# A change to a kernel

A Trainium2 kernel in raw Bass. Each change is traced through the code before it is run; then its result is given, and at the end why.

## The kernel

This version passes the check below. Parts that the changes do not touch are left out, as marked.

~~~python
from contextlib import ExitStack
import concourse.bass as bass
from concourse import mybir
F32 = mybir.dt.float32
F32R = mybir.dt.float32r
BF16 = mybir.dt.bfloat16
F16 = mybir.dt.float16
ALU = mybir.AluOpType
ACT = mybir.ActivationFunctionType
AX_X = mybir.AxisListType.X
P = 128
HEADS = 16
EPS = 1e-5
def gated_cross_attention_block(nc, x, ctx, g_xattn, g_ffn, Wq, Wk, Wv, Wo, W1, b1, W2, b2, out):
    B, S, D = x.shape
    NK = ctx.shape[1]
    FF = W1.shape[0]
    DH = D // HEADS
    KT = D // P
    HH = P // DH
    FT = FF // P
    BLK = 512
    NB = B * S // BLK
    BPB = S // BLK
    SUB = BLK // P
    HK = HH * NK
    TH = -(-HK // P)
    NT = KT * TH
    ROWS = [min(P, HK - t * P) for t in range(TH)]
    VH = DH + 1
    HEADS_OF = [(t * P // NK, (t * P + ROWS[t] - 1) // NK + 1) for t in range(TH)]
    NMX = SUB * KT * 2
    MAX_AFTER = [[0, 0, 2], [2, 2, 2], [2, 2, 2], [1, 1, 0]]
    assert sum(map(sum, MAX_AFTER)) == NMX and FT == 2 * SUB
    assert BPB == 2 and NB >= 4 and HK % 2 == 0 and NT % 2 == 0 and FT % 2 == 0
    x_v = x.rearrange("b t d -> (b t) d").rearrange("(n p s) d -> n p (s d)", p=P, s=SUB)
    out_v = out.rearrange("b t d -> (b t) d").rearrange("(n p s) d -> n p (s d)", p=P, s=SUB)
    with ExitStack() as stack:
        def sb(name, shape, dt=F32):
            return stack.enter_context(nc.sbuf_tensor(name, shape, dt))
# ... lines 41 to 45 left out
        turn = [psum("turn0"), psum("turn1")]
        mxb = [psum("mxb0"), psum("mxb1")]
        o_ps = psum("o_ps")
        y_ps = psum("y_ps")
        ybank = [y_ps, o_ps]
# ... lines 51 to 53 left out
        kmask = sb("kmask", [P, HH])
        vmask = sb("vmask", [P, TH, HH])
        headsel = sb("headsel", [2 * HEADS, KT, HK], BF16)
        keysel = sb("keysel", [NK, HK], F16)
        neg_half = sb("neg_half", [P, SUB])
        Wk_s = sb("Wk_s", [P, KT, D])
        Wv_s = sb("Wv_s", [P, KT, D])
        Wq_s = sb("Wq_s", [P, KT, D])
        Wo_s = sb("Wo_s", [P, KT, D])
        Wq_hi, Wq_lo = sb("Wq_hi", [P, KT, D], F32R), sb("Wq_lo", [P, KT, D], F32R)
        Wo_hi, Wo_lo = sb("Wo_hi", [P, KT, D], F32R), sb("Wo_lo", [P, KT, D], F32R)
        W1T = sb("W1T", [P, KT, FF], F32R)
        W2T = sb("W2T", [P, FT, D], F32R)
        b1_r = sb("b1_r", [FT, P])
        b1_s = sb("b1_s", [P, FT])
        b2_s = sb("b2_s", [P, D])
        b2_g = sb("b2_g", [P, D])
        gates = sb("gates", [P, 2])
        tg = sb("tg", [P, 2])
        wabs = sb("wabs", [P, 2, FT])
# ... lines 74 to 76 left out
        ctx_s = sb("ctx_s", [NK, D])
        ctxT = sb("ctxT", [P, KT, NK])
        K_f = sb("K_f", [P, KT, HK])
        K_hi, K_lo = sb("K_hi", [P, KT, HK], F32R), sb("K_lo", [P, KT, HK], F32R)
        Vn = sb("Vn", [NK, 2, D], F16)
        V_s = sb("V_s", [P, TH, 2, KT, HH, VH], F16)
        xb = [sb(f"xb{i}", [P, SUB, D]) for i in range(2)]
        xr = sb("xr", [P, SUB, D])
# ... lines 85 to 90 stand in the diff
        nm = sb("nm", [P, SUB, HEADS])
        nmb = sb("nmb", [P, SUB, 2 * HEADS], BF16)
        nmT = sb("nmT", [2 * HEADS, BLK], BF16)
        PR = NT // 2
        probs = sb("probs", [P, PR, BLK])
        p_hi, p_lo = sb("p_hi", [P, NT, BLK], F16), sb("p_lo", [P, NT, BLK], F16)
        rz = [sb(f"rz{i}", [P, HEADS]) for i in range(2)]
        o_s = sb("o_s", [P, SUB, D])
        oT_hi, oT_lo = xT_hi, xT_lo
        x2 = sb("x2", [P, SUB, D])
        x2T_hi, x2T_lo = sb("x2T_hi", [P, KT, BLK], F32R), sb("x2T_lo", [P, KT, BLK], F32R)
        h_f = sb("h_f", [P, FT, BLK])
        w12 = h_f[:, :, :].rearrange("p f n -> p (f n)")
        W1_s = w12[:, 0:FT * D].rearrange("p (f n) -> p f n", n=D)
        W2_s = w12[:, FT * D:].rearrange("p (k n) -> p k n", n=FF)
        h_hi, h_lo = sb("h_hi", [P, FT, BLK], F32R), sb("h_lo", [P, FT, BLK], F32R)
        y = [sb(f"y{i}", [P, SUB, D]) for i in range(2)]
# ... lines 108 to 113 left out
        pool_chain = sem("pool_chain")
        ones_set = sem("ones_set")
        tg_set, b2_set = sem("tg_set"), sem("b2_set")
        wq_hi_set, wq_lo_set, wo_hi_set, wo_lo_set = (sem(f"{w}_set") for w in ("wq_hi", "wq_lo", "wo_hi", "wo_lo"))
        wabs_set, wsum_done, thr_step = sem("wabs_set"), sem("wsum_done"), sem("thr_step")
        tneg_set, tern_set = sem("tneg_set"), sem("tern_set")
        wt_done, wt_set = sem("wt_done"), sem("wt_set")
        ctxT_done, ctxT_set, kT_done, k_masked, k_hi_set, k_lo_set = (
# ... lines 122 to 130 stand in the diff
        nmT_done, nmT_set = sem("nmT_done"), sem("nmT_set")
        s_done, exp_done, p_hi_set, p_lo_set, pv_done, rz_set, o_set = (
            sem(s) for s in ("s_done", "exp_done", "p_hi_set", "p_lo_set", "pv_done", "rz_set", "o_set"))
        oT_done, oT_hi_set, oT_lo_set = sem("oT_done"), sem("oT_hi_set"), sem("oT_lo_set")
        wo_done, x2_set, y_base = sem("wo_done"), sem("x2_set"), sem("y_base")
        x2T_done, x2T_hi_set, x2T_lo_set = sem("x2T_done"), sem("x2T_hi_set"), sem("x2T_lo_set")
        f1_done, gelu_done, h_hi_set, h_lo_set, f2_done, y_set = (
            sem(s) for s in ("f1_done", "gelu_done", "h_hi_set", "h_lo_set", "f2_done", "y_set"))
        y_free = [sem(f"y_free{i}") for i in range(2)]
        N_CONST = 15
# ... lines 141 to 150 left out
        def _(sp):
            sp.dma_start(xb[0][:, :, :], x_v[0].rearrange("p (s d) -> p s d", s=SUB)).then_inc(in_x[0], 16)
            sp.dma_start(ctx_s[:, :], ctx[0]).then_inc(in_ctx, 16)
            for w, w_s, w_in in ((Wq, Wq_s, in_wq), (Wk, Wk_s, in_wk), (Wv, Wv_s, in_wv), (Wo, Wo_s, in_wo)):
                sp.dma_start(w_s[:, :, :], w.rearrange("(k p) n -> p k n", p=P)).then_inc(w_in, 16)
            sp.dma_start(gates[:, 0:1], g_xattn.partition_broadcast(P)).then_inc(in_g, 16)
            sp.dma_start(gates[:, 1:2], g_ffn.partition_broadcast(P)).then_inc(in_g, 16)
            sp.dma_start(b2_s[:, :], b2.partition_broadcast(P)).then_inc(in_b2, 16)
            sp.dma_start(b1_r[:, :], b1.rearrange("(f p) -> f p", p=P)).then_inc(in_b1, 16)
            sp.dma_start(xb[1][:, :, :], x_v[1].rearrange("p (s d) -> p s d", s=SUB)).then_inc(in_x[1], 16)
            sp.dma_start(W1_s[:, :, :], W1.rearrange("(f p) n -> p f n", p=P)).then_inc(in_w1, 16)
# ... lines 162 to 167 stand in the diff
                                 ).then_inc(in_x[1 - par], 16)
                if b and batch is not None:
                    sp.wait_ge(ctxT_done, batch)
                    sp.dma_start(ctx_s[:, :], ctx[batch]).then_inc(in_ctx, 16)
                if b and c:
                    sp.wait_ge(x2_set, SUB * n)
# ... lines 174 to 176 left out
            for par in range(2):
                sp.wait_ge(y_free[par], 16 * (NB // 2 + 1))
        @block.gpsimd
        def _(pool):
            done = [0]
            def chain(ins):
                done[0] += 1
                ins.then_inc(pool_chain, 1)
                return done[0]
            def band(t, pattern, width):
                pool.wait_ge(pool_chain, chain(nc.gpsimd.affine_select(
# ... lines 188 to 196 left out
            pool.wait_ge(pool_chain, chain(nc.gpsimd.memset(ident[:, :], 0.0)))
            diagonal(ident[:, :], [[1, P]], 0)
            chain(nc.gpsimd.memset(neg_half[:, :], -0.5))
            for i in range(2):
                nc.gpsimd.memset(y[i][:, 0, 0:1], 0.0).then_inc(y_free[i], 16)
            pool.wait_ge(pool_chain, chain(nc.gpsimd.memset(kmask[:, :], 1.0)))
            band(kmask[:, :], [[DH, HH]], DH)
            def inverse_deviation(which, blk):
# ... lines 205 to 210 stand in the diff
                nc.gpsimd.tensor_tensor(Wq_lo[:, :, :], Wq_s[:, :, :], Wq_hi[:, :, :].bitcast(F32), ALU.subtract
                                        ).then_inc(wq_lo_set, 1)
                pool.wait_ge(pool_chain, chain(nc.gpsimd.memset(vmask[:, :, :], 1.0)))
                pool.wait_ge(pool_chain, chain(nc.gpsimd.affine_select(
                    out=vmask[:, :, :], in_=vmask[:, :, :], pattern=[[P, TH], [-NK, HH]], compare_op=ALU.is_ge,
                    fill=0.0, base=0, channel_multiplier=1)))
                chain(nc.gpsimd.affine_select(
                    out=vmask[:, :, :], in_=vmask[:, :, :], pattern=[[-P, TH], [NK, HH]], compare_op=ALU.is_ge,
                    fill=0.0, base=NK - 1, channel_multiplier=-1))
                sel = headsel[:, :, :].rearrange("r k (h m) -> r k h m", h=HH)
                pool.wait_ge(pool_chain, chain(nc.gpsimd.memset(sel, 0.0)))
                pool.wait_ge(pool_chain, diagonal(sel, [[HH, KT], [1, HH], [0, NK]], 0))
                diagonal(sel, [[HH, KT], [1, HH], [0, NK]], HEADS)
                chain(nc.gpsimd.tensor_copy(ident_b[:, :], ident[:, :]))
                by_key = keysel[:, :].rearrange("r (h m) -> r h m", h=HH)
                pool.wait_ge(pool_chain, chain(nc.gpsimd.memset(by_key, 0.0)))
                diagonal(by_key, [[0, HH], [1, NK]], 0)
                assert done[0] == N_CONST, done
                pool.wait_ge(wo_hi_set, 1)
                nc.gpsimd.tensor_tensor(Wo_lo[:, :, :], Wo_s[:, :, :], Wo_hi[:, :, :].bitcast(F32), ALU.subtract
                                        ).then_inc(wo_lo_set, 1)
                pool.wait_ge(in_b2, 16)
                pool.wait_ge(tg_set, 1)
# ... lines 234 to 239 stand in the diff
                if first:
                    prepare()
                if b:
                    for t in range(NT):
                        pool.wait_ge(p_hi_set, NT * n + t + 1)
# ... lines 245 to 254 stand in the diff
                if b:
                    inverse_deviation(1, n)
                    if second:
                        pool.wait_ge(b2_set, 1)
                    if c:
                        pool.wait_ge(y_free[par], 16 * (own + 1))
                    nc.gpsimd.tensor_tensor(y[par][:, :, :], x2[:, :, :],
                                            b2_g[:, :].unsqueeze(1).broadcast_to([P, SUB, D]), ALU.add
                                            ).then_inc(y_base, 1)
            steps(pool, step)
        @block.scalar
# ... lines 266 to 277 stand in the diff
                        act.wait_ge(s_done, NT * n + t + 1)
                        if c or t >= PR:
                            act.wait_ge(p_lo_set, NT * n + t - PR + 1)
                        nc.scalar.activation(probs[:rows, t % PR, :], ring[t % 2][:rows, :], ACT.Exp
                                             ).then_inc(exp_done, 1)
                def high_part(dst, bank, blk, done, hi_set, h):
                    act.wait_ge(done, KT * blk + h + 1)
                    copy(dst[:, h, :], bank[h][:, :], hi_set)
                def gelu(f):
                    act.wait_ge(f1_done, FT * (n - 1) + f + 1)
                    nc.scalar.activation(h_f[:, f, :], ring[f % 2][:, :], ACT.Gelu, bias=b1_s[:, f:f + 1]
                                         ).then_inc(gelu_done, 1)
                if b:
                    scores(0, 2)
                if c:
                    high_part(x2T_hi, mxb, n - 1, x2T_done, x2T_hi_set, 0)
                if b:
                    scores(2, 3)
# ... lines 296 to 312 stand in the diff
                            act.wait_ge(mx_done, NMX * (n + 1))
                        high_part(qT_hi, turn, n + 1, q_done, q_hi_set, h)
                if first:
                    act.wait_ge(in_wo, 16)
                    copy(Wo_hi[:, :, :], Wo_s[:, :, :], wo_hi_set)
                if c:
                    for f in range(FT):
                        gelu(f)
                if b:
                    if a:
# ... lines 323 to 328 stand in the diff
                                  ).then_inc(y_free[1 - par], 16)
                if second:
                    for g in range(4 * KT):
                        act.wait_ge(wt_done, g + 1)
                        dst = W1T[:, g // 2 % KT, g % 2 * 512:g % 2 * 512 + 512] if g < 2 * KT else (
                            W2T[:, :, :].rearrange("p (q f) (k d) -> p k q f d", q=2, k=KT)[:, (g - 2 * KT) // 2, g % 2])
                        src = ring[g % 2][:, :]
                        if g >= 2 * KT:
                            src = src.rearrange("p (f d) -> p f d", d=P)
                        copy(dst, src, wt_set)
                    act.wait_ge(wt_done, 4 * KT + 1)
                    copy(b1_s[:, :], ring[0][:, 0:FT], wt_set)
            steps(act, step)
# ... lines 342 to 348 stand in the diff
                even, odd = stats[which][:, :, 0:3], stats[which][:, :, 3:6]
                nc.vector.tensor_tensor(diff, even[:, :, 1], odd[:, :, 1], ALU.subtract).then_inc(half_set[which], 1)
                nc.vector.tensor_tensor(total, even[:, :, 1], odd[:, :, 1], ALU.add).then_inc(half_set[which], 1)
# ... lines 352 to 369 stand in the diff
                                        ).then_inc(lo_set, 1)
            nc.vector.memset(ones[:, :], 1.0).then_inc(ones_set, 1)
# ... lines 372 to 377 stand in the diff
                        dve.wait_ge(vn_done, batch)
                    nc.vector.tensor_copy(ctxT[:, :, :], mxb[0][:, 0:KT * P].rearrange("p (k c) -> p k c", k=KT)[:, :, 0:NK]
                                          ).then_inc(ctxT_set, 1)
                def keys():
                    dve.wait_ge(kT_done, batch + 1)
                    if first:
                        dve.wait_ge(pool_chain, 6)
                    for k in range(KT):
                        src = mxb[1][:, k * P:k * P + NK].unsqueeze(1).broadcast_to([P, HH, NK])
                        msk = kmask[:, :].unsqueeze(2).broadcast_to([P, HH, NK])
                        nc.vector.tensor_tensor(K_f[:, k, :].rearrange("p (h m) -> p h m", h=HH), src, msk, ALU.mult
                                                ).then_inc(k_masked, 1)
                def keys_high():
                    if b:
                        dve.wait_ge(s_done, NT * (n + 1))
                    dve.wait_ge(k_masked, KT * (batch + 1))
                    nc.vector.tensor_copy(K_hi[:, :, :], K_f[:, :, :]).then_inc(k_hi_set, 1)
                def keys_low():
                    dve.wait_ge(k_hi_set, batch + 1)
# ... lines 397 to 423 stand in the diff
                    rows = ROWS[t % TH]
                    dve.wait_ge(exp_done, NT * n + t + 1)
                    if t == 0 and c:
                        dve.wait_ge(pv_done, SUB * n)
                    nc.vector.tensor_copy(p_hi[:rows, t, :], probs[:rows, t % PR, :]).then_inc(p_hi_set, 1)
# ... lines 429 to 434 stand in the diff
                    nc.vector.reciprocal(rz[s % 2][:, :], o_v[:, :, DH]).then_inc(rz_set, 1)
                    dve.wait_ge(rz_set, SUB * n + s + 1)
                    nc.vector.tensor_tensor(
                        o_s[:, s, :].rearrange("p (h d) -> p h d", h=HEADS), o_v[:, :, 0:DH],
                        rz[s % 2][:, :].unsqueeze(2).broadcast_to([P, HEADS, DH]), ALU.mult).then_inc(o_set, 1)
                def maxima(g):
                    s, hh = divmod(g, 2 * KT)
                    dve.wait_ge(mx_done, NMX * (n + 1) + g + 1)
                    nc.vector.tensor_reduce(nm[:, s, hh * (HH // 2):(hh + 1) * (HH // 2)],
                                            mxb[g % 2][:, 0:HK // 2].rearrange("p (h m) -> p h m", m=NK), AX_X, ALU.max,
                                            negate=True).then_inc(mx_red, 1)
                def max_parts():
# ... lines 447 to 449 left out
                    nc.vector.tensor_tensor(nmb[:, :, HEADS:], nm[:, :, :], nmb[:, :, 0:HEADS], ALU.subtract
                                            ).then_inc(nm_set, 1)
                def residual(s):
# ... lines 453 to 455 left out
                    if c and s == 0:
                        dve.wait_ge(xn_set[1], SUB * n)
                        dve.wait_ge(y_base, n)
                    nc.vector.scalar_tensor_tensor(x2[:, s, :], ybank[s % 2][:, 0:D], tg[:, 0:1], xr[:, s, :],
                                                   ALU.mult, ALU.add).then_inc(x2_set, 1)
                def mlp_out(s):
                    dve.wait_ge(f2_done, SUB * (n - 1) + s + 1)
                    dve.wait_ge(y_base, n)
                    yv = y[1 - par][:, s, :]
                    nc.vector.scalar_tensor_tensor(yv, ybank[s % 2][:, 0:D], tg[:, 1:2], yv, ALU.mult, ALU.add
                                                   ).then_inc(y_set, 1)
                def weight_sizes():
# ... lines 468 to 471 left out
                    nc.vector.tensor_reduce(wabs[:, 1, :], W2_s[:, :, :].rearrange("p k (c d) -> p (k c) d", d=D),
                                            AX_X, ALU.add, apply_absolute_value=True).then_inc(wabs_set, 1)
                def thresholds():
                    dve.wait_ge(wsum_done, 1)
                    nc.vector.tensor_reduce(wsum[:, :], y_ps[:, 0:2 * FT].rearrange("p (w f) -> p w f", w=2),
                                            AX_X, ALU.add).then_inc(thr_step, 1)
                    dve.wait_ge(thr_step, 1)
                    nc.vector.tensor_scalar(wscale[:, :], wsum[:, :], 1.0 / (D * FF), 1e-8, ALU.mult, ALU.max
                                            ).then_inc(thr_step, 1)
                    dve.wait_ge(thr_step, 2)
                    for i, sign in enumerate((0.5, -0.5)):
                        nc.vector.tensor_scalar(thr[:, i, :], wscale[:, :], sign, None, ALU.mult).then_inc(thr_step, 1)
                    dve.wait_ge(thr_step, 4)
                def ternary(w, w_s):
                    flat = w_s[:, :, :].rearrange("p k n -> p (k n)")
                    half = FT * D // 2
                    for i in range(2):
# ... lines 489 to 493 left out
                        nc.vector.scalar_tensor_tensor(part, part, thr[:, 0, w:w + 1], tneg,
                                                       ALU.is_gt, ALU.subtract).then_inc(tern_set, 1)
                def split(t0, t1):
                    if b:
                        for t in range(t0, t1):
                            p_high(t)
                if a:
                    dve.wait_ge(in_x[1 - par], 16 * ((own if batch is None else batch) + 1))
                    statistics(0, n + 1, xb[1 - par])
# ... lines 503 to 532 stand in the diff
                if a or b:
                    g = 0
                    for r in range(SUB):
                        for i in range(2):
                            if a:
                                for _ in range(MAX_AFTER[r][i]):
                                    maxima(g)
# ... lines 540 to 551 stand in the diff
                if a:
                    max_parts()
                if batch is not None:
                    keys_low()
                if c:
                    mlp_out(0)
                if b:
                    for h in range(KT):
                        low_part(oT_lo, oT_hi, turn, n, oT_hi_set, oT_lo_set, h)
                if a:
                    dve.wait_ge(nmT_done, n + 2)
                    nc.vector.tensor_copy(nmT[:, :], mxb[0][0:2 * HEADS, 0:BLK // 2].bitcast(BF16)).then_inc(nmT_set, 1)
                if c:
                    mlp_out(1)
                if b:
                    for s in range(SUB):
# ... lines 568 to 579 stand in the diff
                    weight_sizes()
                if second:
                    ternary(1, W2_s)
            steps(dve, step)
        @block.tensor
        def _(pe):
            def transposes(src, src_set, bank, blk, done):
                for h in range(KT):
                    for s in range(SUB):
                        if h == 0:
                            pe.wait_ge(src_set, SUB * blk + s + 1)
                        ins = nc.tensor.transpose(bank[h][:, s * P:(s + 1) * P], src[:, s, h * P:(h + 1) * P], ident[:, :])
                    ins.then_inc(done, 1)
            def three(out_, a_hi, a_lo, b_hi, b_lo, first, last):
                nc.tensor.matmul(out_, a_hi, b_hi, start=first, stop=False)
                nc.tensor.matmul(out_, a_lo, b_hi, start=False, stop=False)
# ... lines 596 to 601 stand in the diff
                        rows = ROWS[i]
                        if t == 0:
                            pe.wait_ge(nmT_set, n + 1)
                            pe.wait_ge(k_lo_set, own + 1)
                            pe.wait_ge(q_lo_set, KT * (n + 1))
                        if t >= 2:
                            pe.wait_ge(exp_done, NT * n + t - 1)
                        elif c and batch is not None:
                            pe.wait_ge(wt_set, 4 * KT + 1)
                        cols = slice(i * P, i * P + rows)
                        o = ring[t % 2][:rows, :]
                        nc.tensor.matmul(o, K_hi[:, h, cols], qT_hi[:, h, :], start=True, stop=False)
                        nc.tensor.matmul(o, K_hi[:, h, cols], qT_lo[:, h, :], start=False, stop=False)
                        nc.tensor.matmul(o, K_lo[:, h, cols], qT_hi[:, h, :], start=False, stop=False)
                        nc.tensor.matmul(o, headsel[:, h, cols], nmT[:, :], start=False, stop=True).then_inc(s_done, 1)
                def query():
                    pe.wait_ge(xT_lo_set, KT * (n + 2))
                    if first:
                        pe.wait_ge(wq_lo_set, 1)
                    for h in range(KT):
                        cols = slice(h * P, (h + 1) * P)
                        for k in range(KT):
                            ins = three(turn[h][:, :], Wq_hi[:, k, cols], Wq_lo[:, k, cols], xT_hi[:, k, :], xT_lo[:, k, :],
                                        k == 0, k == KT - 1)
                        ins.then_inc(q_done, 1)
                def context_T():
                    pe.wait_ge(in_ctx, 16 * (batch + 1))
                    if c:
                        pe.wait_ge(x2T_lo_set, KT * n)
                    for k in range(KT):
                        ins = nc.tensor.transpose(mxb[0][:, k * P:k * P + NK], ctx_s[:, k * P:(k + 1) * P],
                                                  ident[0:NK, 0:NK])
                    ins.then_inc(ctxT_done, 1)
                def keys():
                    pe.wait_ge(ctxT_set, batch + 1)
                    if first:
                        pe.wait_ge(in_wk, 16)
                    for h in range(KT):
                        for k in range(KT):
                            ins = nc.tensor.matmul(mxb[1][:, h * P:h * P + NK], Wk_s[:, k, h * P:(h + 1) * P],
# ... lines 642 to 662 stand in the diff
                    if f == 0:
                        pe.wait_ge(x2T_lo_set, KT * n)
                    if f >= 2:
                        pe.wait_ge(gelu_done, FT * (n - 1) + f - 1)
                    elif b:
                        pe.wait_ge(exp_done, NT * n + NT - 1 + f)
                    cols = slice(f * P, (f + 1) * P)
                    for k in range(KT):
                        for part in (x2T_hi, x2T_lo):
                            ins = nc.tensor.matmul(ring[f % 2][:, :], W1T[:, k, cols], part[:, k, :],
                                                   start=(k == 0 and part is x2T_hi),
                                                   stop=(k == KT - 1 and part is x2T_lo))
                    ins.then_inc(f1_done, 1)
                def attend(s):
                    if s == 0:
                        pe.wait_ge(p_lo_set, NT * (n + 1))
                        if second:
                            pe.wait_ge(v_ones_set, 1 + TH)
                        pe.wait_ge(v_set, TH * (own + 1))
                    if s:
                        pe.wait_ge(o_set, SUB * n + s)
                    for h in range(KT):
                        for i in range(TH):
                            r, (h0, h1) = ROWS[i], HEADS_OF[i]
                            for part, w in ((p_hi, 0), (p_lo, 0), (p_hi, 1)):
                                ins = nc.tensor.matmul(
                                    o_ps[:, (h * HH + h0) * VH:(h * HH + h1) * VH],
                                    part[:r, h * TH + i, s * P:(s + 1) * P],
                                    V_s[:r, i, w, h, h0:h1, :].rearrange("p h c -> p (h c)"),
                                    start=(h == 0 and i == 0 and part is p_hi and w == 0),
                                    stop=(h == KT - 1 and i == TH - 1 and w == 1), skip_group_check=True)
                    ins.then_inc(pv_done, 1)
                def max_scores(g):
                    s, hh = divmod(g, 2 * KT)
                    h, i = divmod(hh, 2)
                    if g == 0:
                        pe.wait_ge(q_hi_set, KT * (n + 2))
                        if batch is not None:
                            pe.wait_ge(k_masked, KT * (batch + 1))
                            pe.wait_ge(k_hi_set, batch + 1)
# ... lines 703 to 707 left out
                def project(s):
                    if s == 0:
                        pe.wait_ge(oT_lo_set, KT * (n + 1))
                        if second:
                            pe.wait_ge(wo_lo_set, 1)
                    if s < 2:
                        if c:
                            pe.wait_ge(y_set, SUB * (n - 1) + s + 1)
# ... lines 716 to 718 left out
                    for k in range(KT):
                        o = ybank[s % 2][:, 0:D]
                        nc.tensor.matmul(o, oT_hi[:, k, cols], Wo_hi[:, k, :], start=(k == 0), stop=False)
                        nc.tensor.matmul(o, oT_lo[:, k, cols], Wo_hi[:, k, :], start=False, stop=False)
                        ins = nc.tensor.matmul(o, oT_hi[:, k, cols], Wo_lo[:, k, :], start=False, stop=(k == KT - 1))
                    ins.then_inc(wo_done, 1)
                def mlp_out(s):
                    if s == 0:
                        pe.wait_ge(h_lo_set, FT * n)
# ... lines 728 to 732 left out
                    else:
                        pe.wait_ge(y_set, SUB * (n - 1) + s - 1)
                    cols = slice(s * P, (s + 1) * P)
                    for f in range(FT):
                        for part in (h_hi, h_lo):
                            ins = nc.tensor.matmul(ybank[s % 2][:, 0:D], part[:, f, cols], W2T[:, f, :],
                                                   start=(f == 0 and part is h_hi), stop=(f == FT - 1 and part is h_lo))
                    ins.then_inc(f2_done, 1)
                def ternary_T():
                    for g in range(4 * KT):
                        if g < 2:
                            pe.wait_ge(exp_done, NT)
# ... lines 745 to 747 left out
                        for j in range(4):
                            if g < 2 * KT:
                                src = W1_s[:, g % 2 * 4 + j, g // 2 * P:(g // 2 + 1) * P]
                            else:
                                q = g - 2 * KT
                                ft = q % 2 * 4 + j
                                src = W2_s[:, q // 2, ft * P:(ft + 1) * P]
                            ins = nc.tensor.transpose(ring[g % 2][:, j * P:(j + 1) * P], src, ident[:, :])
                        ins.then_inc(wt_done, 1)
                    pe.wait_ge(in_b1, 16)
                    pe.wait_ge(wt_set, 4 * KT - 1)
                    nc.tensor.transpose(ring[0][:, 0:FT], b1_r[:, :], ident[0:FT, 0:FT]).then_inc(wt_done, 1)
                def max_transposes():
                    pe.wait_ge(nm_set, n + 2)
                    if first:
                        pe.wait_ge(pool_chain, N_CONST)
                    for s in range(SUB):
                        ins = nc.tensor.transpose(mxb[0][0:2 * HEADS, s * P // 2:(s + 1) * P // 2].bitcast(BF16),
                                                  nmb[:, s, :], ident_b[:, :])
                    ins.then_inc(nmT_done, 1)
                if first:
                    pe.wait_ge(pool_chain, 2)
                    context_T()
                if b:
                    scores(0, 2)
# ... lines 773 to 794 stand in the diff
                    nc.tensor.matmul(y_ps[:, 0:2 * FT], ones[:, :], wabs[:, :, :].rearrange("p w f -> p (w f)"),
                                     start=True, stop=True).then_inc(wsum_done, 1)
                g = 0
                for r in range(SUB):
                    for i in range(3):
                        if c and i < 2:
                            mlp_in(2 * r + i)
# ... lines 802 to 809 left out
                if b:
                    if a:
                        pe.wait_ge(q_lo_set, KT * (n + 2))
                    transposes(o_s, o_set, turn, n, oT_done)
                if a:
                    max_transposes()
                if c:
                    mlp_out(1)
                if second:
                    pe.wait_ge(thr_step, 1)
# ... lines 820 to 832 stand in the diff
            steps(pe, step)
_INS = ["x", "ctx_1024", "mask_B_ik0", "g_xattn", "g_ffn", "L0_xattn_Wq", "L0_xattn_Wk", "L0_xattn_Wv", "L0_xattn_Wo",
        "L0_ffn_W1", "L0_ffn_b1", "L0_ffn_W2", "L0_ffn_b2"]
def kernel(**inputs):
    import numpy as _np
    import concourse.bacc as _bacc
# ... lines 839 to 853 left out
~~~

## The check

Each version is built for the chip and then run in the instruction-level simulator with its race detector on. The run must end, and the outputs must be finite and agree with the reference within bounds. A version can fail by a data race, a semaphore race, a deadlock, NaN or inf, wrong values, a read of memory that it has not written, or a refusal by the build. The simulator fills memory that was never written with NaN and refuses most reads of bytes that still belong to an earlier tile. The race detector takes semaphore waits and drains, with what follows from them, as order. Queue order serves between TensorE's matmuls and transposes, except in the row-tile case below; on another engine it does not order a compute instruction's write after an earlier compute instruction's read, whatever the distance. It also counts as data races, when nothing orders them, two engines on one PSUM bank and 32-partition quadrant, reads included; two matmuls from different row tiles of one tiling mode into one bank and quadrant; and two Pool instructions in which different Q7 cores both read or both write the same 16 partitions, the cores being counted from each operand's start partition. A wait on an engine's compute instruction covers its earlier compute instructions. Most reads of SBUF or PSUM bytes last written under another tensor's name are refused, padding included.

## Change 1, to the kernel above

~~~diff
--- before.py
+++ after.py
@@ -85,6 +85,7 @@
         stats = [sb(f"stats{i}", [P, SUB, 6]) for i in range(2)]
         lnp = [sb(f"lnp{i}", [P, 6, SUB]) for i in range(2)]
         rstd = [sb(f"rstd{i}", [P, SUB]) for i in range(2)]
+        shift = [sb(f"shift{i}", [P, SUB]) for i in range(2)]
         xn = [sb(f"xn{i}", [P, SUB, D]) for i in range(2)]
         xT_hi, xT_lo = sb("xT_hi", [P, KT, BLK], F32R), sb("xT_lo", [P, KT, BLK], F32R)
         qT_hi, qT_lo = sb("qT_hi", [P, KT, BLK], F32R), sb("qT_lo", [P, KT, BLK], F32R)
@@ -122,9 +123,9 @@
             sem(s) for s in ("ctxT_done", "ctxT_set", "kT_done", "k_masked", "k_hi_set", "k_lo_set"))
         vn_done, vn_hi_set, vn_set = sem("vn_done"), sem("vn_hi_set"), sem("vn_set")
         v_done, v_set, v_ones_set = sem("v_done"), sem("v_set"), sem("v_ones_set")
-        st_set, half_set, mean_set, sq_set, var_set, ve_set, rstd_set, xn_set = (
+        st_set, half_set, mean_set, sq_set, var_set, ve_set, rstd_set, shift_set, xn_set = (
             [sem(f"{s}{i}") for i in range(2)]
-            for s in ("st_set", "half_set", "mean_set", "sq_set", "var_set", "ve_set", "rstd_set", "xn_set"))
+            for s in ("st_set", "half_set", "mean_set", "sq_set", "var_set", "ve_set", "rstd_set", "shift_set", "xn_set"))
         xT_done, xT_hi_set, xT_lo_set = sem("xT_done"), sem("xT_hi_set"), sem("xT_lo_set")
         q_done, q_hi_set, q_lo_set = sem("q_done"), sem("q_hi_set"), sem("q_lo_set")
         mx_done, mx_red, nm_hi_set, nm_set = sem("mx_done"), sem("mx_red"), sem("nm_hi_set"), sem("nm_set")
@@ -162,6 +163,7 @@
             sp.dma_start(W2_s[:, :, :], W2.rearrange("(k p) n -> p k n", p=P)).then_inc(in_w2, 16)
             def step(n, par, a, b, c, own, batch):
                 first, second = not b and not c, b and not c
+                prep_v = b and par == 0
                 if b and a and c:
                     sp.wait_ge(xn_set[0], SUB * n)
                     sp.dma_start(xb[1 - par][:, :, :], x_v[n + 1].rearrange("p (s d) -> p s d", s=SUB)
@@ -205,6 +207,10 @@
                 pool.wait_ge(ve_set[which], blk + 1)
                 nc.gpsimd.tensor_tensor(rstd[which][:, :], lnp[which][:, 5, :], neg_half[:, :], ALU.pow
                                         ).then_inc(rstd_set[which], 1)
+                pool.wait_ge(mean_set[which], blk + 1)
+                pool.wait_ge(rstd_set[which], blk + 1)
+                nc.gpsimd.tensor_tensor(shift[which][:, :], lnp[which][:, 3, :], rstd[which][:, :], ALU.mult
+                                        ).then_inc(shift_set[which], 1)
             def prepare():
                 pool.wait_ge(in_wq, 16)
                 pool.wait_ge(wq_hi_set, 1)
@@ -234,6 +240,7 @@
                 nc.gpsimd.tensor_scalar(b2_g[:, :], b2_s[:, :], tg[:, 1:2], None, ALU.mult).then_inc(b2_set, 1)
             def step(n, par, a, b, c, own, batch):
                 first, second = not b and not c, b and not c
+                prep_v = b and par == 0
                 if first:
                     pool.wait_ge(pool_chain, 3)
                     inverse_deviation(0, n + 1)
@@ -245,10 +252,10 @@
                         rows = ROWS[t % TH]
                         nc.gpsimd.tensor_tensor(p_lo[:rows, t, :], probs[:rows, t % PR, :], p_hi[:rows, t, :], ALU.subtract
                                                 ).then_inc(p_lo_set, 1)
-                        if t == 1 and a:
+                        if t == 0 and a:
                             inverse_deviation(0, n + 1)
                 if c:
-                    for f in range(FT):
+                    for f in range(FT - 1):
                         pool.wait_ge(h_hi_set, FT * (n - 1) + f + 1)
                         nc.gpsimd.tensor_tensor(h_lo[:, f, :], h_f[:, f, :], h_hi[:, f, :].bitcast(F32), ALU.subtract
                                                 ).then_inc(h_lo_set, 1)
@@ -266,12 +273,20 @@
         def _(act):
             def copy(dst, src, done):
                 nc.scalar.activation(dst, src, ACT.Copy).then_inc(done, 1)
+            def normalize(which, blk, src, transposed):
+                act.wait_ge(shift_set[which], blk + 1)
+                if transposed:
+                    act.wait_ge(transposed, KT * blk)
+                for s in range(SUB):
+                    nc.scalar.activation(xn[which][:, s, :], src[:, s, :], ACT.Identity, bias=shift[which][:, s:s + 1],
+                                         scale=rstd[which][:, s:s + 1]).then_inc(xn_set[which], 1)
             act.wait_ge(in_wq, 16)
             copy(Wq_hi[:, :, :], Wq_s[:, :, :], wq_hi_set)
             act.wait_ge(in_g, 32)
             nc.scalar.activation(tg[:, :], gates[:, :], ACT.Tanh).then_inc(tg_set, 1)
             def step(n, par, a, b, c, own, batch):
                 first, second = not b and not c, b and not c
+                prep_v = b and par == 0
                 def scores(t0, t1):
                     for t in range(t0, t1):
                         rows = ROWS[t % TH]
@@ -296,17 +311,21 @@
                 if c:
                     high_part(x2T_hi, mxb, n - 1, x2T_done, x2T_hi_set, 1)
                 if b:
-                    scores(3, 5)
+                    scores(3, 4)
+                if a:
+                    normalize(0, n + 1, xb[1 - par], None if first else xT_done)
+                if b:
+                    scores(4, 6)
                 if a:
                     if c:
                         act.wait_ge(wo_done, SUB * n)
                     high_part(xT_hi, turn, n + 1, xT_done, xT_hi_set, 0)
                 if b:
-                    scores(5, 6)
+                    scores(6, 7)
                 if a:
                     high_part(xT_hi, turn, n + 1, xT_done, xT_hi_set, 1)
                 if b:
-                    scores(6, NT)
+                    scores(7, NT)
                 if a:
                     for h in range(KT):
                         if b and h == 0:
@@ -323,6 +342,7 @@
                         act.wait_ge(q_done, KT * (n + 2))
                     for h in range(KT):
                         high_part(oT_hi, turn, n, oT_done, oT_hi_set, h)
+                    normalize(1, n, x2, x2T_done if c else None)
                 if c:
                     act.wait_ge(y_set, SUB * n)
                     act.dma_start(out_v[n - 1].rearrange("p (s d) -> p s d", s=SUB), y[1 - par][:, :, :]
@@ -342,7 +362,7 @@
         @block.vector
         def _(dve):
             def statistics(which, blk, src):
-                diff, total, m2, mean, sq, ve = (lnp[which][:, i, :] for i in range(6))
+                diff, total, m2, minus_mean, sq, ve = (lnp[which][:, i, :] for i in range(6))
                 for s in range(SUB):
                     nc.vector.bn_stats(stats[which][:, s, :], src[:, s, :]).then_inc(st_set[which], 1)
                 dve.wait_ge(st_set[which], SUB * (blk + 1))
@@ -352,18 +372,11 @@
                 nc.vector.tensor_tensor(m2, even[:, :, 2], odd[:, :, 2], ALU.add).then_inc(half_set[which], 1)
                 dve.wait_ge(half_set[which], 3 * (blk + 1))
                 nc.vector.scalar_tensor_tensor(sq, diff, D / 4, diff, ALU.mult, ALU.mult).then_inc(sq_set[which], 1)
-                nc.vector.tensor_scalar(mean, total, 0.5, None, ALU.mult).then_inc(mean_set[which], 1)
+                nc.vector.tensor_scalar(minus_mean, total, -0.5, None, ALU.mult).then_inc(mean_set[which], 1)
                 dve.wait_ge(sq_set[which], blk + 1)
                 nc.vector.tensor_tensor(diff, sq, m2, ALU.add).then_inc(var_set[which], 1)
                 dve.wait_ge(var_set[which], blk + 1)
                 nc.vector.tensor_scalar(ve, diff, 1.0 / D, EPS, ALU.mult, ALU.add).then_inc(ve_set[which], 1)
-            def normalize(which, blk, src):
-                dve.wait_ge(mean_set[which], blk + 1)
-                dve.wait_ge(rstd_set[which], blk + 1)
-                for s in range(SUB):
-                    nc.vector.tensor_scalar(xn[which][:, s, :], src[:, s, :], lnp[which][:, 3, s:s + 1],
-                                            rstd[which][:, s:s + 1], ALU.subtract, ALU.mult
-                                            ).then_inc(xn_set[which], 1)
             def low_part(dst, hi, bank, blk, hi_set, lo_set, h):
                 dve.wait_ge(hi_set, KT * blk + h + 1)
                 nc.vector.tensor_tensor(dst[:, h, :], bank[h][:, :], hi[:, h, :].bitcast(F32), ALU.subtract
@@ -372,6 +385,7 @@
             nc.vector.memset(V_s[:, :, :, :, :, :].rearrange("p t w k h c -> p (t w k h c)"), 0.0).then_inc(v_ones_set, 1)
             def step(n, par, a, b, c, own, batch):
                 first, second = not b and not c, b and not c
+                prep_v = b and par == 0
                 def context_T():
                     dve.wait_ge(ctxT_done, batch + 1)
                     if b:
@@ -397,27 +411,27 @@
                     nc.vector.tensor_tensor(K_lo[:, :, :], K_f[:, :, :], K_hi[:, :, :].bitcast(F32), ALU.subtract
                                             ).then_inc(k_lo_set, 1)
                 def values():
-                    dve.wait_ge(vn_done, batch + 1)
-                    if b:
-                        dve.wait_ge(v_done, TH * batch)
-                    nc.vector.tensor_copy(Vn[:, 0, :], turn[0][0:NK, 0:D]).then_inc(vn_hi_set, 1)
-                    dve.wait_ge(vn_hi_set, batch + 1)
-                    nc.vector.tensor_tensor(Vn[:, 1, :], turn[0][0:NK, 0:D], Vn[:, 0, :], ALU.subtract
+                    dve.wait_ge(vn_done, own + 1)
+                    if c:
+                        dve.wait_ge(v_done, TH * own)
+                    nc.vector.tensor_copy(Vn[:, 0, :], y_ps[0:NK, 0:D]).then_inc(vn_hi_set, 1)
+                    dve.wait_ge(vn_hi_set, own + 1)
+                    nc.vector.tensor_tensor(Vn[:, 1, :], y_ps[0:NK, 0:D], Vn[:, 0, :], ALU.subtract
                                             ).then_inc(vn_set, 1)
-                    for t in range(TH):
-                        dve.wait_ge(v_done, TH * batch + t + 1)
-                        if b and t == 0:
-                            dve.wait_ge(pv_done, SUB * (n + 1))
-                        if first and t == 0:
+                def value_rows(t0, t1):
+                    for t in range(t0, t1):
+                        dve.wait_ge(v_done, TH * own + t + 1)
+                        if c and t == 0:
+                            dve.wait_ge(pv_done, SUB * n)
+                        if second and t == 0:
                             dve.wait_ge(pool_chain, N_CONST)
                             dve.wait_ge(v_ones_set, 1)
                         r = ROWS[t]
                         dst = V_s[:r, t].rearrange("p w k h c -> p (w k) h c")[:, :, :, 0:DH]
-                        src = turn[(t + 1) % 2][:r, :].rearrange("p (w h d) -> p w h d", w=2 * KT, h=HH)
+                        src = ybank[(t + 1) % 2][:r, :].rearrange("p (w h d) -> p w h d", w=2 * KT, h=HH)
                         msk = vmask[:r, t, :].unsqueeze(1).unsqueeze(3).broadcast_to([r, 2 * KT, HH, DH])
                         nc.vector.tensor_tensor(dst, src, msk, ALU.mult).then_inc(v_set, 1)
-                    if first:
-                        for t in range(TH):
+                        if second:
                             nc.vector.tensor_copy(V_s[:, t, 0, :, :, DH], vmask[:, t, :].unsqueeze(1).broadcast_to([P, KT, HH])
                                                   ).then_inc(v_ones_set, 1)
                 def p_high(t):
@@ -429,6 +443,10 @@
                 def h_high(f):
                     dve.wait_ge(gelu_done, FT * (n - 1) + f + 1)
                     nc.vector.tensor_copy(h_hi[:, f, :], h_f[:, f, :]).then_inc(h_hi_set, 1)
+                    if f == FT - 1:
+                        dve.wait_ge(h_hi_set, FT * n)
+                        nc.vector.tensor_tensor(h_lo[:, f, :], h_f[:, f, :], h_hi[:, f, :].bitcast(F32), ALU.subtract
+                                                ).then_inc(h_lo_set, 1)
                 def head_outputs(s):
                     dve.wait_ge(pv_done, SUB * n + s + 1)
                     o_v = o_ps[:, 0:HEADS * VH].rearrange("p (h c) -> p h c", c=VH)
@@ -503,30 +521,37 @@
                 split(0, 2)
                 if c:
                     low_part(x2T_lo, x2T_hi, mxb, n - 1, x2T_hi_set, x2T_lo_set, 0)
-                if a:
-                    normalize(0, n + 1, xb[1 - par])
                 if c:
                     low_part(x2T_lo, x2T_hi, mxb, n - 1, x2T_hi_set, x2T_lo_set, 1)
                 split(2, 4)
                 if batch is not None:
                     context_T()
-                split(4, 5)
+                if prep_v:
+                    values()
+                split(4, 6)
                 if a:
                     low_part(xT_lo, xT_hi, turn, n + 1, xT_hi_set, xT_lo_set, 0)
-                split(5, 6)
+                if prep_v:
+                    value_rows(0, 2)
                 if a:
                     low_part(xT_lo, xT_hi, turn, n + 1, xT_hi_set, xT_lo_set, 1)
                 split(6, 7)
                 if batch is not None:
                     keys()
-                split(7, NT)
+                if prep_v:
+                    value_rows(2, 3)
+                split(7, 8)
+                if prep_v:
+                    value_rows(3, 4)
+                split(8, 9)
+                if prep_v:
+                    value_rows(4, TH)
+                split(9, NT)
                 if a:
                     for h in range(KT):
                         low_part(qT_lo, qT_hi, turn, n + 1, q_hi_set, q_lo_set, h)
                 if batch is not None:
                     keys_high()
-                if first:
-                    values()
                 if second:
                     thresholds()
                     ternary(0, W1_s)
@@ -540,12 +565,12 @@
                                     g += 1
                             if c:
                                 h_high(2 * r + i)
-                        if b:
-                            head_outputs(r)
                         if a:
                             for _ in range(MAX_AFTER[r][2]):
                                 maxima(g)
                                 g += 1
+                        if b:
+                            head_outputs(r)
                 else:
                     for f in range(FT):
                         h_high(f)
@@ -568,12 +593,8 @@
                         residual(s)
                     dve.wait_ge(x2_set, SUB * (n + 1))
                     statistics(1, n, x2)
-                    if batch is not None:
-                        values()
                 if c:
                     mlp_out(2)
-                if b:
-                    normalize(1, n, x2)
                 if c:
                     mlp_out(3)
                 if first:
@@ -596,6 +617,7 @@
                 return nc.tensor.matmul(out_, a_hi, b_lo, start=False, stop=last)
             def step(n, par, a, b, c, own, batch):
                 first, second = not b and not c, b and not c
+                prep_v = b and par == 0
                 def scores(t0, t1):
                     for t in range(t0, t1):
                         h, i = divmod(t, TH)
@@ -642,21 +664,23 @@
                                                    ctxT[:, k, 0:NK], start=(k == 0), stop=(k == KT - 1))
                     ins.then_inc(kT_done, 1)
                 def values():
-                    if first:
+                    if second:
                         pe.wait_ge(in_wv, 16)
-                        pe.wait_ge(q_lo_set, KT)
+                    if c:
+                        pe.wait_ge(y_set, SUB * (n - 1))
                     for k in range(KT):
-                        ins = nc.tensor.matmul(turn[0][0:NK, 0:D], ctxT[:, k, :], Wv_s[:, k, :],
+                        ins = nc.tensor.matmul(y_ps[0:NK, 0:D], ctxT[:, k, :], Wv_s[:, k, :],
                                                start=(k == 0), stop=(k == KT - 1))
                     ins.then_inc(vn_done, 1)
-                def value_rows():
-                    pe.wait_ge(vn_set, batch + 1)
-                    if first:
-                        pe.wait_ge(pool_chain, N_CONST)
-                    for t in range(TH):
+                def value_rows(t0, t1):
+                    if t0 == 0:
+                        pe.wait_ge(vn_set, own + 1)
+                        if second:
+                            pe.wait_ge(pool_chain, N_CONST)
+                    for t in range(t0, t1):
                         if t >= 2:
-                            pe.wait_ge(v_set, TH * batch + t - 1)
-                        nc.tensor.matmul(turn[(t + 1) % 2][:ROWS[t], :], keysel[:, t * P:t * P + ROWS[t]],
+                            pe.wait_ge(v_set, TH * own + t - 1)
+                        nc.tensor.matmul(ybank[(t + 1) % 2][:ROWS[t], :], keysel[:, t * P:t * P + ROWS[t]],
                                          Vn[:, :, :].rearrange("m w d -> m (w d)"), start=True, stop=True
                                          ).then_inc(v_done, 1)
                 def mlp_in(f):
@@ -773,22 +797,35 @@
                 if c:
                     transposes(xn[1], xn_set[1], mxb, n - 1, x2T_done)
                 if b:
-                    scores(2, 5)
+                    scores(2, 4)
                 if b and batch is not None:
                     context_T()
+                if prep_v:
+                    values()
+                if b:
+                    scores(4, 6)
                 if a:
                     transposes(xn[0], xn_set[0], turn, n + 1, xT_done)
-                if b:
-                    scores(5, 7)
+                if prep_v:
+                    value_rows(0, 2)
+                if b:
+                    scores(6, 7)
                 if batch is not None:
                     keys()
-                if b:
-                    scores(7, NT)
+                if prep_v:
+                    value_rows(2, 3)
+                if b:
+                    scores(7, 8)
+                if prep_v:
+                    value_rows(3, 4)
+                if b:
+                    scores(8, 9)
+                if prep_v:
+                    value_rows(4, TH)
+                if b:
+                    scores(9, NT)
                 if a:
                     query()
-                if first:
-                    values()
-                    value_rows()
                 if second:
                     pe.wait_ge(wabs_set, 2)
                     pe.wait_ge(ones_set, 1)
@@ -820,13 +857,8 @@
                 if b:
                     for s in range(SUB):
                         project(s)
-                    if batch is not None:
-                        values()
                 if c:
                     mlp_out(2)
-                if b and batch is not None:
-                    value_rows()
-                if c:
                     mlp_out(3)
                 if second:
                     ternary_T()
~~~

### Trace

1. Hunks in order.
- `shift` ×2, `[P, SUB]`, with `shift_set` ×2.
- `prep_v = b and par == 0` on every engine.
- Pool: `shift = lnp[3]*rstd`; `inverse_deviation(0)` after t == 0 instead of t == 1; `h_lo` loop cut to FT-1.
- ACT: `normalize` arrives, writing `xn`; score groups regrouped; `normalize(1)` after `oT_hi`.
- DVE: `minus_mean`; `normalize` removed; `values`/`value_rows` moved to y_ps/o_ps and to `prep_v` steps; last `h_lo` in `h_high`; `head_outputs` after the third maxima group.
- PE: `values` on y_ps, `value_rows` on `ybank`, both between score groups.

2. Numbers. FT = 2*SUB = 8 and NMX = 16 = SUB*KT*2 give KT = 2, D = 256, DH = 16, HH = 8. NK is not printed. The groups `scores(8, 9)` and `scores(9, NT)` and `value_rows(4, TH)` fit TH = 5, NT = 10, PR = 5 (NK 65 to 80). `xb[1 - par]` holding block n+1 makes par = n % 2 and own = n // 2. So `prep_v` holds at n = 0, 2, ..., and the first step is n = -1.

3. Is there space for `shift`? It adds two tensors of 16 bytes of data per partition, a small growth; the total needs shapes that are left out.

4. Is ACT `normalize` legal and equal? It computes rstd*x + shift with shift = -mean*rstd, which is the old (x - mean)*rstd. The Trainium skill, page "ScalarE: Activation LUTs", lets scale and bias be `[128,1]` pointer operands. Identity is listed there among cheap functions. `shift` is written by Pool before `act.wait_ge(shift_set[which], blk + 1)`. That increment follows Pool's own wait on `rstd_set`, so rstd is covered too.

5. Can `lnp`, `rstd`, `shift` or `xn` be overwritten early? For which = 0, DVE's `low_part(xT_lo...)` waits `xT_hi_set`. ACT issues that increment after `normalize(0)`, whose wait covers Pool's shift. The next `statistics(0)` comes later on DVE, and Pool's next rstd follows its `ve_set`. For which = 1, `low_part(x2T_lo...)` in step n+1 serves the same way before `statistics(1, n+1)`. `xn` is guarded by `transposed`: `xT_done >= KT*blk` or `x2T_done >= KT*n`. x2 is guarded by `dve.wait_ge(xn_set[1], SUB * n)`, and xb by sp's wait on `xn_set[0]`.

6. Can the new ACT position hang? At n = 0 ACT runs exps up to t = 3, then needs `shift_set[0]`. Pool produces it after p_lo t = 0, which needs only p_hi t = 0 and the statistics made first on DVE. PE issues `scores(4, 6)` before the xT transposes, and ACT runs exps 4 and 5 before `high_part(xT_hi, ..., 0)`. Exp 5 needs `p_lo_set >= 1`. No cycle appears.

7. `h_lo`: Pool gives 7 and DVE gives 1, so 8 per block. PE's `pe.wait_ge(h_lo_set, FT * n)` needs all 8 in either order. DVE waits `h_hi_set >= FT*n` before reading its own h_hi. PE's wait lies before the next block's `mlp_in`, so no later increment can stand in.

8. `values` at n = 0: PE saw `ctxT_set >= 1` in `keys` of step -1, and y_ps is fresh. At n = 2, `pe.wait_ge(y_set, SUB*(n-1))` is 4, reached by `mlp_out(3)` of step 1. That covers DVE's earlier reads of both y_ps and o_ps. ctxT is rewritten in step 1 only after `dve.wait_ge(vn_done, batch)` = 1. Vn is guarded by `v_done >= TH*own`.

9. `value_rows`, own = 0, through `ybank[(t + 1) % 2]`: t=0 o_ps, t=1 y_ps, t=2 o_ps, t=3 y_ps, t=4 o_ps. PE waits: t=0 `vn_set >= 1`, which ends DVE's reads of y_ps; t=2 `v_set >= 1`; t=3 `v_set >= 2`; t=4 `v_set >= 3`. Each covers the previous tenant of its own bank. The t=3 rows are read out of y_ps by DVE in `value_rows(3, 4)`, giving `v_set = 4`.

10. Who writes the two banks next in step 0? o_ps: `attend(0)`, behind `pe.wait_ge(v_set, TH * (own + 1))` = 5. y_ps: in the second step PE runs `matmul(y_ps[:, 0:2 * FT], ones..., wabs...)`, before the `mlp_in`/`attend` loop. Its guards are `pe.wait_ge(wabs_set, 2)` and `pe.wait_ge(ones_set, 1)`. Does anything earlier give PE `v_set >= 4`? Previously `values` used turn, and y_ps had no earlier tenant there.

11. Trace PE after the t=3 matmul:
- `scores(8, 9)` waits `exp_done >= 7`.
- `value_rows(4, 5)` waits `v_set >= 3`.
- `scores(9, 10)` waits `exp_done >= 8`.
- `query` waits `xT_lo_set >= KT*2`.
- Then the wsum matmul.

DVE's order is: low_part xT (both), value_rows(2,3), split(7,8), value_rows(3,4), split(8,9), value_rows(4,5). The furthest DVE point PE knows directly is t=2's `v_set` = 3.

12. Does `exp_done >= 8` carry more? Exp t=7 waits `p_lo_set >= 7-5+1 = 3`, hence p_hi t=2, which is in `split(2, 4)`. ACT's other waits there (`xT_done`, `shift_set`) lead to PE and to earlier DVE work. `xT_lo_set` precedes `value_rows(2, 3)`. `wabs_set` comes from `weight_sizes()`, placed in the tail of the DVE step, and `ones_set` from before the steps. DVE in step 0 issues `weight_sizes` only if that block is guarded by second; its guard line is not printed, but `thresholds()` in the second step needs `wsum_done`, which needs `wabs_set = 2`. DVE would wait for ever in the passing code were `weight_sizes` in that same step's tail. It therefore belongs to the first step, and gives no order against step 0's reads.

13. So DVE's read of y_ps[:128, 0:512] for t=3 and PE's write of y_ps[:, 0:16] are unordered: same bank, all four quadrants, overlapping bytes. The page "PSUM — Partial Sum Buffer" counts any TensorE write with a VectorE read on one bank and quadrant at the same time as a collision. TensorE queue order helps only between matmuls, not against the DVE reader. For TH = 6 the last y_ps tenant is t=5, whose read is equally unwaited before the wsum matmul.

14. Remaining places. `head_outputs(r)` after the third maxima group delays `o_set`. `attend(r+1)` needs it, and the maxima of round r belong to that round's scores; the PE lines of that loop are left out. `thresholds` reads y_ps after `wsum_done`, in DVE order behind the value reads, so DVE itself is consistent. V_s ones are written per t, and `attend` waits `v_ones_set >= 1 + TH`. Turn in step 0 is free because `scores` t=0 waited `q_lo_set >= KT`.

15. Weighing. No hang or illegal operand was found. One unordered pair stands in step 0: the wsum matmul into y_ps against DVE's `value_rows` read of t=3. In time the read may well finish during `query`, so values would likely be right, but a detector that goes by waits finds no order. The forecast is a data race, on PSUM bank y_ps.

Verdict before the run: it fails with a data race (chance of passing: 10 in 100).

### Result

The version failed with a data race.

~~~text
PsumBankConflict: PSUM bank conflict (core 0): PE WRITE(y_ps) and the earlier DVE READ(y_ps) both use PSUM bank 7, partitions 0-31, and nothing orders them: the earlier instruction is DVE instruction #73 and engine PE is only synchronized with DVE instructions through #70.
Prior Instruction I-1064 : DVE TensorTensor wait:S[v_done]>=4 out=[dt.float16@V_s_set+1632:[[2720, 128], [17, 32], [1, 16]]] in=[dt.float32@y_ps_set:[[512, 128], [1, 512]], dt.float32@vmask_set+24:[[40, 128], [0, 4], [1, 8], [0, 16]]] op=AluOpType.mult  update:S[v_set]++1
Current Instruction I-2095 :  PE Matmult wait:S[ones_set]>=1 out=[dt.float32@y_ps_set:[[512, 128], [1, 16]]] in=[dt.float32@wabs_set:[[16, 128], [1, 16]], dt.float32@ones_set:[[128, 128], [1, 128]]] start_tensor_calc=True stop_tensor_calc=True tile_size=(128, 128) tile_position=(0, 0)  update:S[wsum_done]++1
~~~

## Trying a fix

Step 13 found this: `wsum_done`'s matmul writes y_ps (bank 7) while DVE #73, the `v_done>=4` read for t=3, is unwaited; PE knows DVE only through #70. A `v_set` wait before that write must cover it; waiting for all TH reads also covers TH = 6.

~~~diff
--- before.py
+++ after.py
@@ -829,4 +829,5 @@
                 if second:
                     pe.wait_ge(wabs_set, 2)
+                    pe.wait_ge(v_set, TH * (own + 1))
                     pe.wait_ge(ones_set, 1)
                     nc.tensor.matmul(y_ps[:, 0:2 * FT], ones[:, :], wabs[:, :, :].rearrange("p w f -> p (w f)"),
~~~

In step 0 the new wait asks for TH increments of `v_set`, all issued by DVE before `thresholds()`, so it cannot wait on the sum it guards. PE has issued every `value_rows` and score matmul by then. In later `prep_v` steps `attend(0)` already waits for the same count. The remaining risk is a fault in the left-out loop lines, or one behind this message; a pass is likely. Chance of passing: 86 in 100.

The patched version passed the check.

The run confirms that ordering the matmul behind `v_set` removes the conflict, and no second fault showed; the patched version was not run on a chip. It cures the fault by real order. With TH at 5 a count of 4 would cover y_ps; the fifth gives up a possible overlap of the sum with t = 4's read of o_ps. No other printed place shows the slip: in later `prep_v` steps `mlp_out(0)` waits for all eight increments of `h_lo_set` for the block, one of which DVE makes after its value reads. PE's call of `mlp_out(0)` stands in left-out lines, but `project(0)` waits through `y_set` for its result.

## Why change 1 failed

The rule is the check's, and the Trainium skill's PSUM page agrees: two engines on one PSUM bank and quadrant, a VectorE read against a TensorE write included, must be ordered. Before the change `values` and its rows used turn, so y_ps had no earlier reader to wait for.

On a chip, overlap would raise PSUM_COLLISION and corrupt data; the intervening scores and query matmuls make overlap unlikely, but nothing enforces it.

The trace in hindsight. Steps 10, 11 and 13 decided it, and they hold: the next writer of y_ps, the last count that PE knows, and the unordered pair.

Step 12 is false where it says of `weight_sizes()` that "its guard line is not printed": the last lines of the DVE hunk end with `if first:`, directly before `weight_sizes()`. Its deduction reached the same place, the first step.

The TH that step 2 left to a fit is settled at 5 by the vmask row of 40 = TH × 8 in the message, so step 13's TH = 6 case does not arise. Step 14's order of rounds rested partly on left-out PE lines; the patched version keeps that order and passes.

To carry over. When a change gives a PSUM bank a new tenant, find on every step the next access by another engine to the same bank and quadrants, reads included, and check that some chain of waits, its own or earlier ones in its queue, orders it after the new tenant's last access. Include one-off matmuls guarded only by their own inputs.
